# Vision transformer block with patch embedding, attention and routed expert layers

A Trainium2 kernel in raw Bass, and a series of changes to it. Each change is traced through the code, then its result is given.

The kernel embeds eight images as 257 tokens each, runs 16-head attention over every image, and sends each token to experts through 40 slots of 128 rows. Attention runs as turns over the batches: PE makes `scores`, `scores_t` and `weigh`, ACT makes the exponentials and the copies out of PSUM, VectorE makes the row maxima and `normalize`, Pool and ACT make the bfloat16 splits, and SP moves the stacked operands into the two halves of `qs` and `ks`. Work on batch `b + 1` overlaps batch `b`, so many buffers have two halves picked by parity. Every cross-engine order is a counted semaphore; `exp_done`, `pv_done` and `norm_done` start with `PRE` increments that their waits include. In the expert phase Pool gathers rows into `xg` and scatters weighted results into `acc_rows` by accumulating DMA.

## The inputs

The reference program's inputs, by name, type and shape:

~~~text
x: float32 [8, 5, 128, 128]
cls_tok: float32 [1, 1, 256]
L0_tok_W: float32 [320, 256]
L0_tok_gamma: float32 [256]
L0_attn_w_qkv: float32 [768, 256]
L0_attn_w_out: float32 [256, 256]
L0_attn_b_out: float32 [256]
L0_ffn_gamma: float32 [256]
L0_ffn_beta: float32 [256]
L0_ffn_router_w: float32 [8, 256]
L0_ffn_W1: float32 [8, 256, 1024]
L0_ffn_W2: float32 [8, 1024, 256]
~~~

## The kernel

This version passes the check below. Parts that the changes do not touch are left out, as marked.

~~~python
from contextlib import ExitStack
import concourse.bass as bass
import numpy as np
from concourse import mybir
F32 = mybir.dt.float32
BF16 = mybir.dt.bfloat16
I32 = mybir.dt.int32
ALU = mybir.AluOpType
ACT = mybir.ActivationFunctionType
AX = mybir.AxisListType
P = 128
B, C, IMG = 8, 5, 128
PATCH = 8
GRID = IMG // PATCH
D = 256
NTOK = GRID * GRID + 1
ROWS = B * NTOK
HEADS, HD = 16, 16
E, F = 8, 1024
KC = D // P
FT = 107
NFEAT = C * PATCH * PATCH
CUT = [0, FT, NFEAT - FT]
TT = NTOK + 1
KT = TT // 3
BANK = 512
TILES = GRID
GROUPS, GT = 4, 4
EPS = 1e-5
TEMP = 1.5
SLOTS = (2 * ROWS + E * (P - 1)) // P
QPART = [0, 0, 1, 1, 0, 2]
KPART = [0, 1, 0, 1, 2, 0]
SPLIT = HD * len(QPART)
MROWS = 3
LEAD = 8
INIT = 9
PRE = 2
LOADS = 2 * len(QPART)
T_VM, T_DUMMY, T_IDHI, T_IDLO, T_VALID, T_INV, T_DESC, T_J128, T_I128, T_I40, T_RESET = (
    0, 1, 2, 19, 36, 53, 70, 78, 95, 223, 263)
T_END = T_RESET + E * 17
def shape_tables():
    inv = (1.0 / 10000.0 ** (np.arange(0, HD, 2, dtype=np.float32) / np.float32(HD))).astype(np.float32)
    pos = np.minimum(np.arange(TT), NTOK - 1).astype(np.float32)
    ang = (inv[:, None] * pos[None, :]).astype(np.float32)
    lane = np.arange(P) % HD
# ... lines 48 to 66 left out
    tab[:, T_RESET:T_END] = np.tile(np.arange(17) != 0, E)
    return cos, sin, eye, tri, tab
class Steps:
    def __init__(self, eng, sem, apart=None):
        self.eng, self.sem, self.n, self.turn, self.apart = eng, sem, 0, 0, apart
    def done(self, ins, apart=None):
        ins.then_inc(self.sem, 1)
        self.n += 1
        wait(self.eng, self.sem, self.turn + self.n, apart or self.apart)
    def enter(self, turn, per):
        self.turn, self.start, self.per = turn * per, self.n, per
    def leave(self, turns):
        assert self.n - self.start == self.per, (self.n, self.start, self.per)
        self.n, self.turn = self.start + self.per * turns, 0
def wait(eng, sem, value, apart=None):
    if not isinstance(value, int) or value > 0:
        eng.wait_ge(sem, value)
        if apart is not None and not isinstance(value, int):
            eng.sem_inc(apart, 1)
def vit_block(nc, x, cls_tok, tok_w, tok_gamma, w_qkv, w_out, b_out, f_gamma, f_beta, router_w, w1, w2,
# ... lines 87 to 89 left out
    def at(name, shape, dt, offset):
        return nc.alloc_sbuf_tensor_at(name, shape, dt, offset=offset)
    def size(shape, dt):
        n = 1
        for s in shape[1:]:
            n *= s
        return (n * (2 if dt == BF16 else 4) + 31) // 32 * 32
    class Region:
        def __init__(self, start):
            self.end = start
        def add(self, name, shape, dt=F32):
            t = at(name, shape, dt, self.end)
            self.end += size(shape, dt)
            return t
    with ctx:
# ... lines 105 to 191 left out
        E_EARLY = 6
# ... lines 193 to 217 left out
        s_ps = ctx.enter_context(nc.psum_tensor("s_ps", [P, 2 * BANK], F32))
        st_ps = [ctx.enter_context(nc.psum_tensor(f"st_ps{i}", [P, 2 * BANK], F32)) for i in range(2)]
        o_ps = ctx.enter_context(nc.psum_tensor("o_ps", [P, BANK], F32))
        m_ps = ctx.enter_context(nc.psum_tensor("m_ps", [P, BANK], F32))
        bank = [s_ps[:, 0:BANK], s_ps[:, BANK:], st_ps[0][:, 0:BANK], st_ps[0][:, BANK:],
                st_ps[1][:, 0:BANK], st_ps[1][:, BANK:], o_ps[:, :], m_ps[:, :]]
        split_rows = nc.dram_tensor("split_rows", [3, 4, P, TT], BF16).ap()
        xn_rows = nc.dram_tensor("xn_rows", [ROWS, D], F32).ap()
        acc_rows = nc.dram_tensor("acc_rows", [ROWS + P, D], F32).ap()
        def sem(name):
            return ctx.enter_context(nc.semaphore(name))
# ... lines 229 to 248 left out
        zb_ready, v_ready, v_written = sem("zb_ready"), sem("v_ready"), sem("v_written")
        s_ready, s_read, mp_ready, mt_ready, mt_copied = (
            sem("s_ready"), sem("s_read"), sem("mp_ready"), sem("mt_ready"), sem("mt_copied"))
        mrow_in = [sem(f"mrow_in{g}") for g in range(4)]
        st_ready, exp_done, pv_done, norm_done = sem("st_ready"), sem("exp_done"), sem("pv_done"), sem("norm_done")
        bias_added = sem("bias_added")
        oa_ready, op_ready, h1_ready, oa_used = sem("oa_ready"), sem("op_ready"), sem("h1_ready"), None
        stats3, stats4, rstd3, rstd4 = sem("stats3"), sem("stats4"), sem("rstd3"), sem("rstd4")
        base_ready, xn_ready, xn_turned, xnt_ready, lg_ready, lg_read = (
            sem("base_ready"), sem("xn_ready"), sem("xn_turned"), sem("xnt_ready"), sem("lg_ready"), sem("lg_read"))
        xn_out, acc_out = [sem("xn_out0"), sem("xn_out1")], sem("acc_out")
        ro_d, ex_ready, mask_ready, rank_ready, oh_ready, wp_ready, wv_ready, list_ready, route_done = (
            sem("ro_d"), sem("ex_ready"), sem("mask_ready"), sem("rank_ready"), sem("oh_ready"),
            sem("wp_ready"), sem("wv_ready"), sem("list_ready"), sem("route_done"))
        xg_in = [sem("xg_in0"), sem("xg_in1")]
        x_turned, xgt_ready, g1_ready, silu_done, t_ready, ht_ready, g2_ready, y_ready, y_added = (
            sem("x_turned"), sem("xgt_ready"), sem("g1_ready"), sem("silu_done"), sem("t_ready"),
            sem("ht_ready"), sem("g2_ready"), sem("y_ready"), sem("y_added"))
        out_done = sem("out_done")
        TOK_DMAS = 8 + 3 + 3
        RAW_DMAS = 4
        SMALL_DMAS = 6
        zt_b = zt[:, :, :].rearrange("p k (b t) -> p k b t", t=TT)
        zt_grid = zt_b[:, :, :, 1:NTOK].rearrange("p k b (h w) -> p k b h w", w=GRID)
        at_b = attn_t[:, :, :].rearrange("p g (b t) -> p g b t", t=TT)
        at_grid = at_b[:, :, :, 1:NTOK].rearrange("p g b (h w) -> p g b h w", w=GRID)
        def has_s_kind(kind, j):
            return kind != "first" if j < LEAD else kind != "last"
        def s_of(b, j):
            return (b, j + LEAD) if j < LEAD else (b + 1, j - LEAD)
        def misc_uses(b, kind):
            uses = []
# ... lines 281 to 287 left out
        def read_of(use):
            _, what, b, n = use
            s, per = {"p": (rot_in, 4), "v": (v_written, 3), "mt": (mt_copied, 4)}[what]
            return s, b * per + n + 1
        def before(b, kind):
            if kind == "first":
                return (0, "p", 0, 3)
            return (14, "v", b, 2)
        TURNS = [(-1, "first"), (None, "loop"), (B - 2, "short"), (B - 1, "last")]
        def all_turns(eng, body):
            body(-1, 1, "first")
            with eng.Fori(0, (B - 2) // 2, 1) as i:
                for par in range(2):
                    body(2 * i + par, par, "loop")
            body(B - 2, 0, "short")
            body(B - 1, 1, "last")
        def tile_pairs(eng, t0, t1, body):
            if t0 < 2:
                body(t0, t0 % 2)
                body(t0 + 1, (t0 + 1) % 2)
                t0 += 2
            if t0 < t1:
                with eng.Fori(0, (t1 - t0) // 2, 1) as i:
                    body(2 * i + t0, t0 % 2)
                    body(2 * i + (t0 + 1), (t0 + 1) % 2)
        block = ctx.enter_context(nc.Block())
        @block.sync
        def _(sp):
            for b in range(B):
                sp.dma_start(xin[b * GRID:(b + 1) * GRID, :, :, :].rearrange("p (c r) w q -> p c (r w q)", c=C),
                             x[b].rearrange("c (h r) w -> h c (r w)", r=PATCH)).then_inc(tok_in, 16)
            sp.dma_start(wt[:, 0, :], tok_w[0:FT, :]).then_inc(tok_in, 16)
            sp.dma_start(wt[:, 1, :], tok_w[FT:2 * FT, :]).then_inc(tok_in, 16)
            sp.wait_ge(init_done, 1)
            sp.dma_start(wt[1:FT, 2, :], tok_w[2 * FT:NFEAT, :]).then_inc(tok_in, 16)
            w1_v = w1.rearrange("e (k p) f -> p e k f", p=P)
            w2_v = w2.rearrange("e (k p) d -> p e k d", p=P)
            for e in range(E_EARLY):
                sp.dma_start(w1_sb[:, e, :, :], w1_v[:, e, :, :]).then_inc(w_early_in, 16)
            def store_split(bb):
                wait(sp, rot_done, 4 * (bb + 1), apart=sp_passed)
                wait(sp, stack_in, 16 * LOADS * bb)
                sp.dma_start(split_rows.rearrange("r c p t -> p r c t"), parts[:, :, :, :]).then_inc(split_out, 16)
            def load_stack(bb, par, cold):
                wait(sp, split_out, 16 * (bb + 1), apart=sp_passed)
                if not cold:
                    wait(sp, st_ready, HEADS * (bb - 1) + 1)
                    wait(sp, s_ready, HEADS * (bb - 1) + 1)
                for dst, c0, pick in ((qs, 0, QPART), (ks, 2, KPART)):
                    src = split_rows[:, c0:c0 + 2, :, :].rearrange("r c (h i) t -> r i (c h) t", i=HD)
                    for r, part in enumerate(pick):
                        sp.dma_start(dst[r * HD:(r + 1) * HD, par, :, :], src[part]).then_inc(stack_in, 16)
            def max_rows(bb, par, g):
                wait(sp, mt_copied, 4 * bb + g + 1)
                for r in range(MROWS):
                    sp.dma_start(qs[SPLIT + r:SPLIT + r + 1, par, 4 * g:4 * g + 4, :],
                                 mtb[4 * r:4 * r + 4, g % 2, :]).then_inc(mrow_in[g], 16)
            def turn(b, par, kind):
                if kind != "first":
                    max_rows(b, par, 1)
                    if kind != "last":
                        load_stack(b + 1, 1 - par, False)
                    max_rows(b, par, 2)
                    max_rows(b, par, 3)
                if kind != "last":
                    max_rows(b + 1, 1 - par, 0)
                if kind in ("first", "loop"):
                    store_split(b + 2)
            store_split(0)
            load_stack(0, 0, True)
            all_turns(sp, turn)
            sp.wait_ge(norm_done, PRE + 4 * B)
            sp.wait_ge(proj_ready, 4 * B)
            for e in range(E_EARLY, E):
                sp.dma_start(w1_sb[:, e, :, :], w1_v[:, e, :, :]).then_inc(w_late_in, 16)
            for e in range(E):
                sp.dma_start(w2_sb[:, e, :, :], w2_v[:, e, :, :]).then_inc(w_late_in, 16)
            sp.wait_ge(y_added, 16 * SLOTS)
            acc_b = acc_rows[0:TILES * P].rearrange("(w b h) d -> b h w d", w=GRID, b=B)
            for b in range(B):
                sp.dma_start(out[b, 1:NTOK, :].rearrange("(h w) d -> h w d", w=GRID), acc_b[b]).then_inc(out_done, 16)
            sp.dma_start(out[:, 0, :], acc_rows[TILES * P:ROWS, :]).then_inc(out_done, 16)
            sp.wait_ge(out_done, 16 * (B + 1))
        @block.gpsimd
        def _(pool):
            step = Steps(pool, pool_step, apart=pool_passed)
            pool.memset(wt[:, 2, :], 0.0).then_inc(init_done, 1)
            for n, (ap, value) in enumerate(((mv1[:, :, :], 1.0), (mv2[:, :, :], 1.0), (mhalf[:, :], -0.5),
                                             (onesb[:, :], 1.0), (ks[SPLIT:SPLIT + MROWS, :, :, :], 1.0),
                                             (vv[:, :, :, :, HD:32], 1.0), (lgt[:, :, :], 0.0))):
                pool.wait_ge(init_done, n + 1)
# ... lines 379 to 383 left out
            def rstd(mv, rs, t0, t1, p, ready):
                step.done(pool.tensor_scalar(rs[0:p, t0:t1], mv[0:p, t0:t1, 1], EPS, None, ALU.add))
                pool.tensor_tensor(out=rs[0:p, t0:t1], in0=rs[0:p, t0:t1], in1=mhalf[0:p, t0:t1],
                                   op=ALU.pow).then_inc(ready, 1)
# ... lines 388 to 395 left out
            def turn_rot(bb, c):
                wait(pool, rot_in, 4 * bb + c + 1)
                s = c
                step.done(pool.tensor_tensor(out=rot2[:, s, :], in0=rot2[:, s, :], in1=sin[:, :], op=ALU.mult))
                pool.tensor_tensor(out=rot1[:, s, :], in0=rot1[:, s, :], in1=rot2[:, s, :],
                                   op=ALU.add).then_inc(x_ready, 1)
            def rest1(bb, c):
                wait(pool, p1_ready, 4 * bb + c + 1)
                wait(pool, x_ready, 4 * bb + c + 1)
                s = c
                pool.tensor_tensor(out=rot2[:, s, :], in0=rot1[:, s, :], in1=parts[:, 0, c, :],
                                   op=ALU.subtract).then_inc(r_ready, 1)
            def rest2(bb, c):
                wait(pool, p2_ready, 4 * bb + c + 1)
                s = c
                pool.tensor_tensor(out=parts[:, 2, c, :], in0=rot2[:, s, :], in1=parts[:, 1, c, :],
                                   op=ALU.subtract).then_inc(rot_done, 1)
            def max_parts(bb, g):
                s = g % 2
                wait(pool, s_read, HEADS * bb + 4 * g + 4, apart=pool_passed)
                wait(pool, mt_ready, 4 * bb + g - 1, apart=pool_passed)
                step.done(pool.tensor_scalar(mneg[:, s, :, :], mx[:, s, :, :], -1.0, None, ALU.mult))
                step.done(pool.tensor_copy(mpt[:, s, :, 0, :], mneg[:, s, :, :]))
# ... lines 419 to 422 left out
            def copy_z(bb):
                wait(pool, v_ready, 3 * bb, apart=pool_passed)
                pool.tensor_copy(zb[:, :, :], zt_b[:, :, bb, :]).then_inc(zb_ready, 1)
            PER_TURN = 4 + 4 * 4
            def turn(b, par, kind):
                if kind != "first":
                    max_parts(b, 2)
                mids = kind in ("first", "loop")
                if mids:
                    turn_rot(b + 2, 0)
                    turn_rot(b + 2, 1)
                    rest1(b + 2, 0)
                if kind != "first":
                    max_parts(b, 3)
                if mids:
                    rest2(b + 2, 0)
                    turn_rot(b + 2, 2)
                    rest1(b + 2, 1)
                if kind != "last":
                    copy_z(b + 1)
                if mids:
                    rest2(b + 2, 1)
                    turn_rot(b + 2, 3)
                    rest1(b + 2, 2)
                if kind != "last":
                    max_parts(b + 1, 0)
                if mids:
                    rest2(b + 2, 2)
                    rest1(b + 2, 3)
                    rest2(b + 2, 3)
                if kind != "last":
                    max_parts(b + 1, 1)
                if kind == "first":
                    pool.tensor_tensor(out=h_tok[:, 0:TILES, :], in0=h_tok[:, 0:TILES, :],
                                       in1=bout[:, :].unsqueeze(1).to_broadcast([P, TILES, D]),
                                       op=ALU.add).then_inc(bias_added, 1)
                    pool.tensor_tensor(out=h_tok[0:B, 16, :], in0=h_tok[0:B, 16, :], in1=bout[0:B, :],
                                       op=ALU.add).then_inc(bias_added, 1)
# ... lines 461 to 473 left out
            turn(-1, 1, "first")
            with pool.Fori(0, (B - 2) // 2, 1) as i:
                step.enter(i, 2 * PER_TURN)
                for par in range(2):
                    turn(2 * i + par, par, "loop")
                step.leave((B - 2) // 2)
            turn(B - 2, 0, "short")
            turn(B - 1, 1, "last")
# ... lines 482 to 487 left out
                    rstd(mv2, rs2, GT * (g - 1), GT * g, P, rstd4)
            pool.wait_ge(stats4, TILES + 1)
            rstd(mv2, rs2, GT * (GROUPS - 1), TILES + 1, P, rstd4)
            pool.wait_ge(wp_ready, 1)
            for n in (1, 2):
                pool.tensor_tensor(out=vals[:, :, 3 + n, :], in0=vals[:, :, 2, :],
                                   in1=wpart[:, n, :].unsqueeze(2).to_broadcast([P, 34, SLOTS]),
                                   op=ALU.mult).then_inc(wv_ready, 1)
            pool.wait_ge(route_done, 1)
            pool.wait_ge(xn_out[0], 16 * 9)
            pool.wait_ge(xn_out[1], 16 * 8)
            pool.wait_ge(acc_out, 16 * 3)
            def gather(t, par):
                wait(pool, x_turned, t - 1)
                wait(pool, xg_in[par], 8 * (t - par), apart=pool_passed)
                step.done(pool.tensor_copy(g_idx[:, par, :], gid[:, bass.ds(t, 1)]))
                pool.indirect_dma_start(xg[:, par, :], None, xn_rows[:, :],
                                        bass.IndirectOffsetOnAxis(g_idx[:, par, :], 0)).then_inc(xg_in[par], 16)
            def scatter(t, par):
                wait(pool, y_added, 16 * t, apart=pool_passed)
                step.done(pool.tensor_copy(s_idx[:, par, :], sid[:, bass.ds(t, 1)]))
                wait(pool, y_ready, t + 1, apart=pool_passed)
                pool.indirect_dma_start(acc_rows[:, :], bass.IndirectOffsetOnAxis(s_idx[:, par, :], 0),
                                        yb[:, par, :], None, compute_op=ALU.add).then_inc(y_added, 16)
            gather(0, 0)
            gather(1, 1)
            for t in range(2):
                gather(t + 2, t)
                scatter(t, t)
            with pool.Fori(0, (SLOTS - 4) // 2, 1) as i:
                step.enter(i, 4)
                for par in range(2):
                    gather(2 * i + par + 4, par)
                    scatter(2 * i + par + 2, par)
                step.leave((SLOTS - 4) // 2)
            scatter(SLOTS - 2, 0)
            scatter(SLOTS - 1, 1)
        @block.scalar
        def _(act):
            act.dma_start(eye[:, :], eye_in).then_inc(tok_in, 16)
            act.dma_start(gam_t[:, :], tok_gamma.unsqueeze(0).to_broadcast([P, D])).then_inc(tok_in, 16)
            act.dma_start(h_tok[0:B, 16, :], cls_tok[0].to_broadcast([B, D])).then_inc(tok_in, 16)
            act.dma_start(wq_raw[:, :, :], w_qkv.rearrange("(o p) i -> p o i", p=P)).then_inc(raw_in, 16)
            act.dma_start(wo_in[:, :, :], w_out.rearrange("(o p) i -> p o i", p=P)).then_inc(raw_in, 16)
# ... lines 532 to 538 left out
            def copy_x(w, par):
                wait(act, tok_turned, w - 1)
                act.activation(xs[:, par, :].rearrange("p (r q) -> p r q", q=PATCH), xin[:, :, w, :],
                               ACT.Copy).then_inc(xs_ready, 1)
            def copy_h(w, par):
                wait(act, tok_proj, w + 1)
                act.activation(h_tok[:, w, :], bank[2 + par][:, 0:D], ACT.Copy).then_inc(h_raw, 1)
# ... lines 546 to 554 left out
            for g in range(GROUPS):
                if g < GROUPS - 1:
                    tile_pairs(act, GT * g, GT * (g + 1), lambda w, par: (copy_h(w, par), copy_x(w + 2, par)))
                else:
                    for w in range(GT * g, GT * (g + 1)):
                        copy_h(w, w % 2)
# ... lines 561 to 568 left out
            def part1(bb, c):
                wait(act, x_ready, 4 * bb + c + 1)
                if c == 0:
                    wait(act, split_out, 16 * bb)
                act.activation(parts[:, 0, c, :], rot1[:, c, :], ACT.Copy).then_inc(p1_ready, 1)
            def part2(bb, c):
                wait(act, r_ready, 4 * bb + c + 1)
                act.activation(parts[:, 1, c, :], rot2[:, c, :], ACT.Copy).then_inc(p2_ready, 1)
            def copy_v(bb, par, t):
                wait(act, v_ready, 3 * bb + t + 1)
                wait(act, pv_done, PRE + HEADS * (bb - 1))
                dst = vv[:, par, t, :, 0:HD]
                src = m_ps[0:KT, 0:D].rearrange("p (h i) -> p h i", i=HD)
                scale = tab[0:KT, T_VM:T_VM + 1] if t == 2 else 1.0
                act.activation(dst, src, ACT.Copy, scale=scale).then_inc(v_written, 1)
            def copy_mt(bb, g):
                wait(act, mt_ready, 4 * bb + g + 1)
                act.activation(mtb[:, g % 2, :], m_ps[0:12, :].bitcast(BF16)[:, 0:TT], ACT.Copy).then_inc(mt_copied, 1)
            def turn(b, par, kind):
                mids = kind in ("first", "loop")
                for j in range(HEADS):
                    if kind != "first":
                        n = HEADS * b + j
                        wait(act, st_ready, n + 1)
                        wait(act, pv_done, PRE + n - 1)
                        act.activation(pt[0:KT, j % 2, :], st_ps[j % 2][0:KT, 0:3 * TT], ACT.Exp,
                                       scale=1.0 / HD ** 0.5).then_inc(exp_done, 1)
                        if j in (1, 5, 9):
                            copy_mt(b, j // 4 + 1)
                    if mids:
                        if j in (6, 8, 10, 12):
                            part1(b + 2, (j - 6) // 2)
                        if j in (8, 10, 12, 14):
                            part2(b + 2, (j - 8) // 2)
                    if kind != "last":
                        if j == 12:
                            copy_v(b + 1, 1 - par, 0)
                        if j == 13:
                            copy_mt(b + 1, 0)
                            copy_v(b + 1, 1 - par, 1)
                        if j == 14:
                            copy_v(b + 1, 1 - par, 2)
            act.wait_ge(init_done, INIT)
            act.sem_inc(exp_done, PRE)
            for c in range(4):
                part1(0, c)
                part2(0, c)
            all_turns(act, turn)
            def copy_xnt(w, par, p=P):
                wait(act, xn_turned, w + 1)
                act.dma_start(xn_rows[bass.ds(w * P, p), :], xn[0:p, par, :]).then_inc(xn_out[par], 16)
                wait(act, lg_ready, w - 1)
                act.activation(xnt[:, par, :, 0:p], bank[2 + par][:, 0:KC * p].rearrange("p (k q) -> p k q", k=KC),
                               ACT.Copy).then_inc(xnt_ready, 1)
            tile_pairs(act, 0, TILES, copy_xnt)
            copy_xnt(TILES, 0, B)
            act.wait_ge(base_ready, TILES + 1)
            act.dma_start(acc_rows[0:TILES * P].rearrange("(w p) d -> p w d", p=P), h_tok[:, 0:TILES, :]).then_inc(acc_out, 16)
            act.dma_start(acc_rows[TILES * P:ROWS, :], h_tok[0:B, TILES, :]).then_inc(acc_out, 16)
            act.dma_start(acc_rows[ROWS:ROWS + P, :], h_tok[:, 0, :]).then_inc(acc_out, 16)
            act.wait_ge(ro_d, 1)
            act.activation(prob[:, :, :], tmp8[:, :, :], ACT.Exp, scale=1.0 / TEMP).then_inc(ex_ready, 1)
            def copy_xgt(t, par):
                wait(act, x_turned, t + 1)
                act.activation(xgt[:, par, :, :], bank[4][:, 0:D].rearrange("p (k q) -> p k q", k=KC),
                               ACT.Copy).then_inc(xgt_ready, 1)
            def silu(t, par):
                for half in range(2):
                    wait(act, g1_ready, 2 * t + half + 1)
                    wait(act, t_ready, 2 * t - 2)
                    act.activation(hb[:, par, half * BANK:(half + 1) * BANK], bank[half], ACT.Silu).then_inc(silu_done, 1)
# ... lines 640 to 646 left out
        def _(dve):
# ... lines 648 to 670 left out
            def copy_xt(w, par):
                wait(dve, tok_turned, w + 1)
                wait(dve, tok_proj, w - 1)
                dve.tensor_copy(xt[:, par, :, :], bank[par][0:FT, 0:3 * P].rearrange("p (c q) -> p c q", c=3)).then_inc(xt_ready, 1)
            def aggregate(w, par, mv, done, p):
                step.done(dve.bn_aggr(bag[0:p, par, :], bst[0:p, par, :]))
                dve.tensor_copy(mv[0:p, w, :], bag[0:p, par, :]).then_inc(done, 1)
            def stats(w, par, mv, done, p=P):
                step.done(dve.bn_stats(bst[0:p, par, :], h_tok[0:p, w, :]), apart=dve_passed)
                aggregate(w, par, mv, done, p)
            def norm(dst, src, w, mv, rs, p=P):
                return dve.tensor_scalar(dst, src, mv[0:p, w, 0:1], rs[0:p, w:w + 1] if isinstance(w, int)
                                         else rs[0:p, bass.ds(w, 1)], ALU.subtract, ALU.mult)
            def tok_stats(w, par):
                wait(dve, h_raw, w + 1, apart=dve_passed)
                stats(w, par, mv1, stats1)
            def tok_norm(w, par):
                step.done(norm(h_tok[:, w, :], h_tok[:, w, :], w, mv1, rs1))
                step.done(dve.tensor_tensor(out=h_tok[:, w, :], in0=h_tok[:, w, :], in1=gam_t[:, :], op=ALU.mult), apart=dve_passed)
                stats(w, par, mv2, stats2)
            def tok_z(w, par):
                wait(dve, z_turned, w - 1)
                norm(zs[:, par, :], h_tok[:, w, :], w, mv2, rs2).then_inc(z_ready, 1)
# ... lines 694 to 725 left out
            ROTATE = [2 * i + 1 for i in range(8)] + [2 * i for i in range(8)]
            ROTATE = ROTATE + [HD + i for i in ROTATE]
            SUMS = [HD + i for i in range(HD)] * 2
            def rotate(bb, c):
                wait(dve, proj_ready, 4 * bb + c + 1)
                wait(dve, rot_done, 4 * (bb - 1) + c + 1, apart=dve_passed)
                dve.stream_shuffle(rot2[:, c, :], m_ps[:, 0:TT], ROTATE)
                dve.tensor_tensor(out=rot1[:, c, :], in0=m_ps[:, 0:TT], in1=cos[:, :], op=ALU.mult).then_inc(rot_in, 1)
            def maximum(bb, h):
                wait(dve, s_ready, HEADS * bb + h + 1)
                if h % 4 == 0:
                    wait(dve, mp_ready, 4 * bb + h // 4 - 1)
# ... lines 738 to 740 left out
            def normalize(bb, g):
                wait(dve, pv_done, PRE + HEADS * bb + 4 * g + 4)
                step.done(dve.reciprocal(rec[:, :], o_ps[:, 0:TT]), apart=dve_passed)
                step.done(dve.stream_shuffle(shf[:, :], rec[:, :], SUMS))
                dve.tensor_tensor(out=at_b[:, g, bb, :], in0=o_ps[:, 0:TT], in1=shf[:, :], op=ALU.mult).then_inc(norm_done, 1)
            def turn(b, par, kind):
                for j in range(HEADS):
                    if has_s_kind(kind, j):
                        maximum(*s_of(b, j))
                    if kind != "first" and j in (4, 8, 12):
                        normalize(b, j // 4 - 1)
                    if kind in ("first", "loop") and j in (4, 6, 8, 10):
                        rotate(b + 2, (j - 4) // 2)
                if kind != "first":
                    normalize(b, 3)
            dve.wait_ge(small_in, 16 * SMALL_DMAS)
            dve.sem_inc(norm_done, PRE)
            for c in range(4):
                rotate(0, c)
            turn(-1, 1, "first")
            with dve.Fori(0, (B - 2) // 2, 1) as i:
                step.enter(i, 2 * 8)
                for par in range(2):
                    turn(2 * i + par, par, "loop")
                step.leave((B - 2) // 2)
            turn(B - 2, 0, "short")
            turn(B - 1, 1, "last")
            def copy_oa(w, par):
                wait(dve, op_ready, w - 1)
                dve.tensor_copy(oa[:, par, :, :].rearrange("p g (b h) -> p g b h", b=B), at_grid[:, :, :, :, w]).then_inc(oa_ready, 1)
            def residual(w, par, p=P):
                wait(dve, op_ready, w + 1)
                step.done(dve.tensor_tensor(out=h_tok[0:p, w, :], in0=bank[par][0:p, 0:D], in1=h_tok[0:p, w, :], op=ALU.add), apart=dve_passed)
                step.done(dve.bn_stats(bst[0:p, par, :], h_tok[0:p, w, :]), apart=dve_passed)
                aggregate(w, par, mv1, stats3, p)
            def norm_u(w, par, p=P):
                step.done(norm(ut[0:p, par, :], h_tok[0:p, w, :], w, mv1, rs1, p), apart=dve_passed)
                step.done(dve.bn_stats(bst[0:p, par, :], ut[0:p, par, :]), apart=dve_passed)
                aggregate(w, par, mv2, stats4, p)
            def norm_x(w, par, p=P):
                wait(dve, xn_turned, w - 1)
                wait(dve, xn_out[par], 8 * (w - par))
                step.done(norm(ut[0:p, par, :], h_tok[0:p, w, :], w, mv1, rs1, p))
                step.done(norm(xn[0:p, par, :], ut[0:p, par, :], w, mv2, rs2, p))
                dve.tensor_tensor(out=h_tok[0:p, w, :], in0=h_tok[0:p, w, :], in1=ut[0:p, par, :], op=ALU.add).then_inc(base_ready, 1)
                step.done(dve.tensor_tensor(out=xn[0:p, par, :], in0=xn[0:p, par, :], in1=gam_f[0:p, :], op=ALU.mult))
                dve.tensor_tensor(out=xn[0:p, par, :], in0=xn[0:p, par, :], in1=bet_f[0:p, :], op=ALU.add).then_inc(xn_ready, 1)
            def copy_lg(w, par, p=P):
                wait(dve, lg_ready, w + 1)
                dve.tensor_copy(lgt[0:p, w, :], bank[4 + par][0:p, 0:E]).then_inc(lg_read, 1)
            def norm_xl(w, par):
                norm_x(w, par)
                copy_lg(w - 1, 1 - par)
            dve.wait_ge(norm_done, PRE + 4 * B)
            dve.wait_ge(bias_added, 2)
            copy_oa(0, 0)
            for g in range(GROUPS + 2):
                if g < GROUPS - 1:
                    loop(g, lambda w, par: (copy_oa(w + 1, 1 - par), residual(w, par)), 3)
                elif g == GROUPS - 1:
                    for w in range(GT * g, GT * (g + 1)):
                        if w + 1 < TILES:
                            copy_oa(w + 1, 1 - w % 2)
                        else:
                            wait(dve, op_ready, TILES - 1)
                            dve.tensor_copy(oa[:, 0, :, 0:B], at_b[:, :, :, 0]).then_inc(oa_ready, 1)
# ... lines 807 to 813 left out
                if g >= 2:
                    dve.wait_ge(rstd4, g - 1)
                    if g == 2:
# ... lines 817 to 819 left out
                        norm_xl(3, 1)
                    else:
                        loop(g - 2, norm_xl, 3)
            norm_x(TILES, 0, B)
            copy_lg(TILES - 1, 1)
            copy_lg(TILES, 0, B)
            def b17(ap):
                return ap.unsqueeze(2).to_broadcast([P, 17, E])
# ... lines 828 to 876 left out
            def b34(ap, n):
                return ap.unsqueeze(2).to_broadcast([P, 34, n])
            dve.tensor_tensor(out=vals[:, :, 2, :], in0=b34(poaf[:, :], SLOTS),
                              in1=tab[:, T_I40:T_I40 + SLOTS].unsqueeze(1).to_broadcast([P, 34, SLOTS]),
                              op=ALU.is_equal).then_inc(wp_ready, 1)
            dve.wait_ge(wp_ready, 1)
            for k in range(2):
                for n, t0 in ((0, T_IDHI), (1, T_IDLO)):
                    dve.tensor_tensor(out=vals[:, 17 * k:17 * k + 17, n, :], in0=vals[:, 17 * k:17 * k + 17, 2, :],
                                      in1=tab[:, t0:t0 + 17].unsqueeze(2).to_broadcast([P, 17, SLOTS]), op=ALU.mult)
            dve.tensor_tensor(out=vals[:, :, 3, :], in0=vals[:, :, 2, :], in1=b34(wpart[:, 0, :], SLOTS), op=ALU.mult)
            dve.wait_ge(xn_out[0], 16 * 9)
            dve.wait_ge(xn_out[1], 16 * 8)
            dve.tensor_tensor(out=ohp[:, :, :], in0=b34(popf[:, :], P),
                              in1=tab[:, T_I128:T_I128 + P].unsqueeze(1).to_broadcast([P, 34, P]),
                              op=ALU.is_equal).then_inc(oh_ready, 1)
            step.done(dve.tensor_tensor(out=ecmp[:, :, :], in0=ntl[0:1, 1:2, :].to_broadcast([1, SLOTS, E]),
                                        in1=tab[0:1, T_I40:T_I40 + SLOTS].unsqueeze(2).to_broadcast([1, SLOTS, E]), op=ALU.is_le))
            step.done(dve.tensor_reduce(out=esum[:, :], in_=ecmp[:, :, :], op=ALU.add, axis=AX.X))
            step.done(dve.tensor_scalar(eid[:, :], esum[:, :], float(E - 1), None, ALU.min))
            dve.wait_ge(list_ready, 1)
            step.done(dve.tensor_copy(lst[:, :, :], bank[2][:, 0:6 * SLOTS].rearrange("p (v s) -> p v s", v=6)))
# ... lines 899 to 913 left out
            def scale_y(t, par):
                wait(dve, g2_ready, t + 1)
                wait(dve, y_added, 16 * (t - 1))
                dve.tensor_scalar(yb[:, par, :], bank[5 + par][:, 0:D], lwt[:, bass.ds(t, 1)], None, ALU.mult).then_inc(y_ready, 1)
            dve.wait_ge(route_done, 1)
            tile_pairs(dve, 0, SLOTS, lambda t, par: (copy_ht(t, par), scale_y(t, par)))
        @block.tensor
        def _(pe):
            def mm(out_, lhs, rhs, start, stop):
                return pe.matmul(out_, lhs, rhs, start=start, stop=stop)
# ... lines 924 to 980 left out
            def wide(ps, lhs, rhs):
                for t in range(3):
                    l = lhs(t)
                    if t == 1:
                        a = BANK - TT
                        mm(ps[0:KT, TT:BANK], l, rhs[:, 0:a], True, True)
                        mm(ps[0:KT, BANK:2 * TT], l, rhs[:, a:TT], True, True)
                    else:
                        last = mm(ps[0:KT, t * TT:(t + 1) * TT], l, rhs, True, True)
                return last
            def scores(bb, par, h):
                if h == 0:
                    wait(pe, stack_in, 16 * LOADS * (bb + 1))
                wait(pe, s_read, HEADS * bb + h)
                wide(s_ps, lambda t: qs[0:SPLIT, par, h, t * KT:(t + 1) * KT], ks[0:SPLIT, par, h, :]).then_inc(s_ready, 1)
            def scores_t(bb, par, h):
                if h % 4 == 0:
                    wait(pe, mrow_in[h // 4], 16 * MROWS * (bb + 1))
                wait(pe, exp_done, PRE + HEADS * bb + h - 1)
                wide(st_ps[h % 2], lambda t: ks[0:SPLIT + MROWS, par, h, t * KT:(t + 1) * KT],
                     qs[0:SPLIT + MROWS, par, h, :]).then_inc(st_ready, 1)
            def weigh(bb, par, h):
                wait(pe, exp_done, PRE + HEADS * bb + h + 1)
                if h == 0:
                    wait(pe, v_written, 3 * (bb + 1))
                if h % 4 == 0:
                    wait(pe, norm_done, PRE + 4 * bb + h // 4)
                r0 = 32 * (h % 4)
                for t in range(3):
                    last = mm(o_ps[r0:r0 + 32, 0:TT], vv[:, par, t, h, :], pt[0:KT, h % 2, t * TT:(t + 1) * TT], t == 0, t == 2)
                last.then_inc(pv_done, 1)
            def misc(use, prev):
                _, what, bb, n_ = use
                s_, v_ = read_of(prev)
                wait(pe, s_, v_)
                if what == "p":
# ... lines 1017 to 1019 left out
                elif what == "v":
# ... lines 1021 to 1023 left out
                    last.then_inc(v_ready, 1)
                else:
                    wait(pe, mp_ready, 4 * bb + n_ + 1)
                    dst = m_ps[0:12, :].bitcast(BF16)
# ... lines 1028 to 1031 left out
            def turn(b, par, kind):
                uses = misc_uses(b, kind)
                prev = before(b, kind)
                for j in range(HEADS):
                    if has_s_kind(kind, j):
                        bb, h = s_of(b, j)
                        scores(bb, par if j < LEAD else 1 - par, h)
                    if kind != "first":
                        scores_t(b, par, j)
                        if j > 0:
                            weigh(b, par, j - 1)
                    for use in uses:
                        if int(use[0]) == j:
                            misc(use, prev)
                            prev = use
                if kind != "first":
                    weigh(b, par, HEADS - 1)
            pe.wait_ge(zt_done, 1)
            prev = None
            for c in range(4):
                use = (0, "p", 0, c)
                if prev is None:
# ... lines 1054 to 1056 left out
                    last.then_inc(proj_ready, 1)
                else:
                    misc(use, prev)
                prev = use
            pe.wait_ge(init_done, INIT)
            pe.sem_inc(pv_done, PRE)
            all_turns(pe, turn)
            def out_project(w, par, p=P):
# ... lines 1065 to 1069 left out
            def turn_xn(w, par, p=P):
                wait(pe, xn_ready, w + 1)
                wait(pe, xnt_ready, w - 1)
                for k in range(KC):
                    last = pe.transpose(bank[2 + par][:, k * p:(k + 1) * p], xn[0:p, par, k * P:(k + 1) * P], eye[0:p, 0:p])
                last.then_inc(xn_turned, 1)
            def logits(w, par, p=P):
                wait(pe, xnt_ready, w + 1)
                wait(pe, lg_read, w - 1)
                for k in range(KC):
                    last = mm(bank[4 + par][0:p, 0:E], xnt[:, par, k, 0:p], r_t[:, k, :], k == 0, k == KC - 1)
                last.then_inc(lg_ready, 1)
            pe.wait_ge(norm_done, PRE + 4 * B)
            for g in range(GROUPS):
                tile_pairs(pe, GT * g, GT * (g + 1), out_project)
                if g == GROUPS - 1:
                    out_project(TILES, 0, B)
                if g >= 2:
                    tile_pairs(pe, GT * (g - 2), GT * (g - 1), lambda w, par: (turn_xn(w, par), logits(w, par)))
            tile_pairs(pe, GT * 2, GT * 4, lambda w, par: (turn_xn(w, par), logits(w, par)))
            turn_xn(TILES, 0, B)
            logits(TILES, 0, B)
            pe.wait_ge(mask_ready, 1)
            flat = mask[:, :, :].rearrange("p t e -> p (t e)")
            mm(bank[0][:, 0:17 * E], trib[:, :], flat, True, True).then_inc(rank_ready, 1)
            mm(bank[1][:, 0:17 * E], onesb[:, :], flat, True, True).then_inc(rank_ready, 1)
            pe.wait_ge(oh_ready, 1)
            pe.wait_ge(wv_ready, 2)
            for c in range(34):
                last = mm(bank[2][:, 0:6 * SLOTS], ohp[:, c, :], vals[:, c, :, :].rearrange("p v s -> p (v s)"), c == 0, c == 33)
            last.then_inc(list_ready, 1)
            def turn_g(t, par):
                wait(pe, xg_in[par], 8 * (t - par) + 16)
                wait(pe, xgt_ready, t)
                for k in range(KC):
                    last = pe.transpose(bank[4][:, k * P:(k + 1) * P], xg[:, par, k * P:(k + 1) * P], eye[:, :])
                last.then_inc(x_turned, 1)
            def gemm1(t, par, half, e):
                if half == 0:
                    wait(pe, xgt_ready, t + 1)
                wait(pe, silu_done, 2 * t - 1 + half)
                for k in range(KC):
# ... lines 1112 to 1128 left out
            def expert(t):
                return pe.value_load(eid[0:1, bass.ds(t, 1)], min_val=0, max_val=E - 1)
            pe.wait_ge(route_done, 1)
            pe.wait_ge(w_early_in, 16 * E_EARLY)
# ... lines 1133 to 1150 left out
def kernel(x, cls_tok, L0_tok_W, L0_tok_gamma, L0_attn_w_qkv, L0_attn_w_out, L0_attn_b_out, L0_ffn_gamma,
# ... lines 1152 to 1160 left out
    args = {k: nc.dram_tensor(k, v.shape, mybir.dt.from_np(v.dtype), kind="ExternalInput").ap() for k, v in data.items()}
    args["out"] = nc.dram_tensor("out", (B, NTOK, D), F32, kind="ExternalOutput").ap()
# ... lines 1163 to 1166 left out
~~~

## The check

Each version is built for the chip and then run in the instruction-level simulator with its race detector on. The run must end, and the outputs must be finite and agree with the reference within bounds. A version can fail by a data race (a PSUM bank conflict among them), a semaphore race, a deadlock, NaN or inf, wrong values, a read of memory that it has not written, or a refusal by the build. The simulator fills memory that was never written with NaN and refuses most reads of bytes that still belong to an earlier tile.

## Change 1, to the kernel above

~~~diff
--- before.py
+++ after.py
@@ -35,7 +35,7 @@
 MROWS = 3
 LEAD = 8
 INIT = 9
-PRE = 2
+PRE = 1
 LOADS = 2 * len(QPART)
 T_VM, T_DUMMY, T_IDHI, T_IDLO, T_VALID, T_INV, T_DESC, T_J128, T_I128, T_I40, T_RESET = (
     0, 1, 2, 19, 36, 53, 70, 78, 95, 223, 263)
@@ -331,8 +331,8 @@
             def load_stack(bb, par, cold):
                 wait(sp, split_out, 16 * (bb + 1), apart=sp_passed)
                 if not cold:
-                    wait(sp, st_ready, HEADS * (bb - 1) + 1)
-                    wait(sp, s_ready, HEADS * (bb - 1) + 1)
+                    wait(sp, st_ready, HEADS * (bb - 1))
+                    wait(sp, s_ready, HEADS * (bb - 1))
                 for dst, c0, pick in ((qs, 0, QPART), (ks, 2, KPART)):
                     src = split_rows[:, c0:c0 + 2, :, :].rearrange("r c (h i) t -> r i (c h) t", i=HD)
                     for r, part in enumerate(pick):
@@ -356,7 +356,7 @@
             store_split(0)
             load_stack(0, 0, True)
             all_turns(sp, turn)
-            sp.wait_ge(norm_done, PRE + 4 * B)
+            sp.wait_ge(norm_done, 4 * B)
             sp.wait_ge(proj_ready, 4 * B)
             for e in range(E_EARLY, E):
                 sp.dma_start(w1_sb[:, e, :, :], w1_v[:, e, :, :]).then_inc(w_late_in, 16)
@@ -511,15 +511,12 @@
                                         yb[:, par, :], None, compute_op=ALU.add).then_inc(y_added, 16)
             gather(0, 0)
             gather(1, 1)
-            for t in range(2):
-                gather(t + 2, t)
-                scatter(t, t)
-            with pool.Fori(0, (SLOTS - 4) // 2, 1) as i:
+            with pool.Fori(0, (SLOTS - 2) // 2, 1) as i:
                 step.enter(i, 4)
                 for par in range(2):
-                    gather(2 * i + par + 4, par)
-                    scatter(2 * i + par + 2, par)
-                step.leave((SLOTS - 4) // 2)
+                    gather(2 * i + par + 2, par)
+                    scatter(2 * i + par, par)
+                step.leave((SLOTS - 2) // 2)
             scatter(SLOTS - 2, 0)
             scatter(SLOTS - 1, 1)
         @block.scalar
@@ -583,6 +580,10 @@
                 act.activation(dst, src, ACT.Copy, scale=scale).then_inc(v_written, 1)
             def copy_mt(bb, g):
                 wait(act, mt_ready, 4 * bb + g + 1)
+                if g >= 2:
+                    wait(act, mrow_in[g - 2], 16 * MROWS * (bb + 1))
+                else:
+                    wait(act, mrow_in[g + 2], 16 * MROWS * bb)
                 act.activation(mtb[:, g % 2, :], m_ps[0:12, :].bitcast(BF16)[:, 0:TT], ACT.Copy).then_inc(mt_copied, 1)
             def turn(b, par, kind):
                 mids = kind in ("first", "loop")
@@ -754,7 +755,6 @@
                 if kind != "first":
                     normalize(b, 3)
             dve.wait_ge(small_in, 16 * SMALL_DMAS)
-            dve.sem_inc(norm_done, PRE)
             for c in range(4):
                 rotate(0, c)
             turn(-1, 1, "first")
@@ -1004,7 +1004,7 @@
                 if h == 0:
                     wait(pe, v_written, 3 * (bb + 1))
                 if h % 4 == 0:
-                    wait(pe, norm_done, PRE + 4 * bb + h // 4)
+                    wait(pe, norm_done, 4 * bb + h // 4)
                 r0 = 32 * (h % 4)
                 for t in range(3):
                     last = mm(o_ps[r0:r0 + 32, 0:TT], vv[:, par, t, h, :], pt[0:KT, h % 2, t * TT:(t + 1) * TT], t == 0, t == 2)
@@ -1079,7 +1079,7 @@
                 for k in range(KC):
                     last = mm(bank[4 + par][0:p, 0:E], xnt[:, par, k, 0:p], r_t[:, k, :], k == 0, k == KC - 1)
                 last.then_inc(lg_ready, 1)
-            pe.wait_ge(norm_done, PRE + 4 * B)
+            pe.wait_ge(norm_done, 4 * B)
             for g in range(GROUPS):
                 tile_pairs(pe, GT * g, GT * (g + 1), out_project)
                 if g == GROUPS - 1:
~~~

The change lowers `PRE`, drops the initial increment of `norm_done` and restates several waits on it, lowers two `load_stack` thresholds, folds the peeled gather and scatter turns into the loop, and adds `mrow_in` waits to `copy_mt`. Two things are to be checked: whether `qs` and `ks` are fully read before `load_stack` refills them, and whether every engine's wait on `norm_done` asks for a count that `normalize` reaches.

`scores` and `scores_t` of batch `bb` read half `bb % 2` of `qs` and `ks`, and each call adds 1 to `s_ready` or `st_ready` on the last matmul of `wide`. `load_stack(bb, ...)` refills the half that batch `bb - 2` used. Batches 0 to `bb - 2` make `HEADS * (bb - 1)` increments on each semaphore, and the Trainium skill's page "TensorE: Matmul & The Clock Gate" states that matmuls complete in program order. The lowered counts cover every reader.

`normalize` adds 1 to `norm_done` four times in each of turns 0 to 7, so without the `sem_inc` the count ends at 32. SP, `weigh` and PE's final wait now ask for at most `4 * B` = 32. VectorE's own line `dve.wait_ge(norm_done, PRE + 4 * B)` is untouched and asks for 1 + 32 = 33.

All 32 increments precede that line in VectorE's own stream, so nothing can raise the count. `norm_x` never posts `xn_ready`, `turn_xn` never posts `xn_turned`, `copy_xnt` on ACT stays parked, and SP never sees `y_added` reach 16 * 40.

Verdict: it deadlocks.

Result: the version deadlocked.

~~~text
DeadlockException: Deadlock detected!
simulate(): machine quiescent with 49 timeline(s) still parked — deadlock:
  core 0 I-1001: parked on DeviceAcquire { device: Engine { engine: Pool, component: WAIT_STAGE }, role: OTHER, parts: DeviceParts { mask: 65535, mode: 0 } }
  core 0 I-1003: parked on DeviceAcquire { device: Engine { engine: Pool, component: WAIT_STAGE }, role: OTHER, parts: DeviceParts { mask: 65535, mode: 0 } }
  core 0 I-1005: parked on DeviceAcquire { device: Engine { engine: Pool, component: WAIT_STAGE }, role: OTHER, parts: DeviceParts { mask: 65535, mode: 0 } }
  core 0 I-1007: parked on DeviceAcquire { device: Engine { engine: Pool, component: WAIT_STAGE }, role: OTHER, parts: DeviceParts { mask: 65535, mode: 0 } }
[cut]
~~~

## Change 2, to the kernel above

~~~diff
--- before.py
+++ after.py
@@ -331,8 +331,8 @@
             def load_stack(bb, par, cold):
                 wait(sp, split_out, 16 * (bb + 1), apart=sp_passed)
                 if not cold:
-                    wait(sp, st_ready, HEADS * (bb - 1) + 1)
-                    wait(sp, s_ready, HEADS * (bb - 1) + 1)
+                    wait(sp, st_ready, HEADS * (bb - 1))
+                    wait(sp, s_ready, HEADS * (bb - 1))
                 for dst, c0, pick in ((qs, 0, QPART), (ks, 2, KPART)):
                     src = split_rows[:, c0:c0 + 2, :, :].rearrange("r c (h i) t -> r i (c h) t", i=HD)
                     for r, part in enumerate(pick):
~~~

The change lowers by one the counts of `st_ready` and `s_ready` for which `load_stack` waits before it refills a half of `qs` and `ks`. Two things are to be checked: whether every matmul that reads the half being refilled has finished at the new counts, and whether all `stack_in` increments of one `load_stack` have landed before the next one starts.

`turn(b, par, kind)` on SP calls `load_stack(b + 1, 1 - par, False)`, and half `1 - par` last held batch `b - 1`. Its readers are the 16 `scores` and 16 `scores_t` calls of that batch. Each call puts its increment on the last matmul that `wide` issues, and PE completes matmuls in program order. After batches 0 to `b - 1`, `s_ready` and `st_ready` have each received 16 * b increments, which is `HEADS * (bb - 1)` for `bb = b + 1`. The dropped 1 stood for head 0 of batch `b`, which reads the other half. For `bb = 1` the count is 0, and half 1 has had no reader.

One `load_stack` issues `LOADS` = 12 transfers, each adding 16 to `stack_in`. `store_split(bb)` waits for `16 * LOADS * bb`, the transfers of loads 0 to `bb - 1`, before it issues the store that brings `split_out` to `16 * (bb + 1)`. `load_stack(bb, ...)` waits for exactly that count, so two loads are never in flight together.

Verdict: it passes the check.

Result: the version passed the check.

## Change 3, on top of change 2

~~~diff
--- before.py
+++ after.py
@@ -35,7 +35,7 @@
 MROWS = 3
 LEAD = 8
 INIT = 9
-PRE = 2
+PRE = 1
 LOADS = 2 * len(QPART)
 T_VM, T_DUMMY, T_IDHI, T_IDLO, T_VALID, T_INV, T_DESC, T_J128, T_I128, T_I40, T_RESET = (
     0, 1, 2, 19, 36, 53, 70, 78, 95, 223, 263)
@@ -356,7 +356,7 @@
             store_split(0)
             load_stack(0, 0, True)
             all_turns(sp, turn)
-            sp.wait_ge(norm_done, PRE + 4 * B)
+            sp.wait_ge(norm_done, 4 * B)
             sp.wait_ge(proj_ready, 4 * B)
             for e in range(E_EARLY, E):
                 sp.dma_start(w1_sb[:, e, :, :], w1_v[:, e, :, :]).then_inc(w_late_in, 16)
@@ -511,15 +511,12 @@
                                         yb[:, par, :], None, compute_op=ALU.add).then_inc(y_added, 16)
             gather(0, 0)
             gather(1, 1)
-            for t in range(2):
-                gather(t + 2, t)
-                scatter(t, t)
-            with pool.Fori(0, (SLOTS - 4) // 2, 1) as i:
+            with pool.Fori(0, (SLOTS - 2) // 2, 1) as i:
                 step.enter(i, 4)
                 for par in range(2):
-                    gather(2 * i + par + 4, par)
-                    scatter(2 * i + par + 2, par)
-                step.leave((SLOTS - 4) // 2)
+                    gather(2 * i + par + 2, par)
+                    scatter(2 * i + par, par)
+                step.leave((SLOTS - 2) // 2)
             scatter(SLOTS - 2, 0)
             scatter(SLOTS - 1, 1)
         @block.scalar
@@ -754,7 +751,6 @@
                 if kind != "first":
                     normalize(b, 3)
             dve.wait_ge(small_in, 16 * SMALL_DMAS)
-            dve.sem_inc(norm_done, PRE)
             for c in range(4):
                 rotate(0, c)
             turn(-1, 1, "first")
@@ -791,7 +787,7 @@
             def norm_xl(w, par):
                 norm_x(w, par)
                 copy_lg(w - 1, 1 - par)
-            dve.wait_ge(norm_done, PRE + 4 * B)
+            dve.wait_ge(norm_done, 4 * B)
             dve.wait_ge(bias_added, 2)
             copy_oa(0, 0)
             for g in range(GROUPS + 2):
@@ -1004,7 +1000,7 @@
                 if h == 0:
                     wait(pe, v_written, 3 * (bb + 1))
                 if h % 4 == 0:
-                    wait(pe, norm_done, PRE + 4 * bb + h // 4)
+                    wait(pe, norm_done, 4 * bb + h // 4)
                 r0 = 32 * (h % 4)
                 for t in range(3):
                     last = mm(o_ps[r0:r0 + 32, 0:TT], vv[:, par, t, h, :], pt[0:KT, h % 2, t * TT:(t + 1) * TT], t == 0, t == 2)
@@ -1079,7 +1075,7 @@
                 for k in range(KC):
                     last = mm(bank[4 + par][0:p, 0:E], xnt[:, par, k, 0:p], r_t[:, k, :], k == 0, k == KC - 1)
                 last.then_inc(lg_ready, 1)
-            pe.wait_ge(norm_done, PRE + 4 * B)
+            pe.wait_ge(norm_done, 4 * B)
             for g in range(GROUPS):
                 tile_pairs(pe, GT * g, GT * (g + 1), out_project)
                 if g == GROUPS - 1:
~~~

The change sets `PRE` to 1, removes the initial increment of `norm_done` and takes `PRE` out of its waits, and folds the peeled gather and scatter turns into the loop. Two things are to be checked: whether every wait on `norm_done` matches the number of `normalize` calls it stands for, and whether the loop visits each slot once with waits that protect `xg` and `acc_rows` from its first turn.

`normalize(bb, g)` reads `o_ps` and adds 1 to `norm_done`, four times per batch, so `4 * bb + g` calls come before group `g` of batch `bb`. `weigh` at `h = 4 * g` starts overwriting `o_ps` and waits for `4 * bb + h // 4`, the same number; for the first group it is 0. The final waits on SP, VectorE and PE ask for 4 * 8 = 32, all the calls. `PRE` still starts `exp_done` and `pv_done`, whose waits carry the same `PRE`, so both sides drop by 1; the smallest that a loop forms, `PRE + n - 1`, becomes 0.

`SLOTS` is (4112 + 1016) // 128 = 40, and the loop makes 19 trips. `gather` takes slots 2 to 39 after 0 and 1, and `scatter` takes 0 to 37 before 38 and 39. Each trip has the four `step.done` calls of `step.enter(i, 4)`. `gather(2, 0)` waits for `x_turned` >= 1 and `xg_in[0]` >= 16, so `turn_g(0, ...)` has read `xg[:, 0, :]`. `scatter(t, ...)` waits for `y_added` >= 16 * t, so accumulating transfers into `acc_rows` never overlap.

Verdict: it passes the check.

Result: the version passed the check.

## Change 4, to the kernel above

~~~diff
--- before.py
+++ after.py
@@ -583,6 +583,10 @@
                 act.activation(dst, src, ACT.Copy, scale=scale).then_inc(v_written, 1)
             def copy_mt(bb, g):
                 wait(act, mt_ready, 4 * bb + g + 1)
+                if g >= 2:
+                    wait(act, mrow_in[g - 2], 16 * MROWS * (bb + 1))
+                else:
+                    wait(act, mrow_in[g + 2], 16 * MROWS * bb)
                 act.activation(mtb[:, g % 2, :], m_ps[0:12, :].bitcast(BF16)[:, 0:TT], ACT.Copy).then_inc(mt_copied, 1)
             def turn(b, par, kind):
                 mids = kind in ("first", "loop")
~~~

The change makes `copy_mt` wait on an `mrow_in` semaphore before it overwrites a half of `mtb`. Two things are to be checked: whether the transfers that each new wait names can complete without anything that ACT does only after that wait, and whether the chosen semaphore and count stand for the last `max_rows` transfers that read `mtb[:, g % 2, :]`.

ACT calls `copy_mt(b, 1)`, `copy_mt(b, 2)` and `copy_mt(b, 3)` at j = 1, 5 and 9 of turn `b`, and `copy_mt(b + 1, 0)` at j = 13. Just before, except in turn -1, its Exp of head j waited for `st_ready` >= 16 * b + j + 1. By these four points, in that order, PE has passed the `mrow_in` waits of `scores_t`: index 3 for 48 * b at head 12 of batch `b - 1`, and indices 0, 1 and 2 for 48 * (b + 1) at heads 0, 4 and 8 of batch `b`. These are the four new counts, so each is met when ACT arrives. For batch 0 the counts on indices 2 and 3 are 0.

`mtb` has two halves, and `copy_mt(bb, g)` overwrites group `g - 2` of the same batch or group `g + 2` of batch `bb - 1`. `max_rows` reads a group with three transfers, 48 counts per batch on `mrow_in[g]`, so the counts name those readers. Further transfers on that semaphore wait for an `mt_copied` that ACT posts after this copy, since the Trainium skill's page "PSUM — Partial Sum Buffer" calls ScalarE's queue strict FIFO.

Verdict: it passes the check.

Result: the version passed the check.

## Change 5, on top of change 3

~~~diff
--- before.py
+++ after.py
@@ -256,11 +256,11 @@
         stats3, stats4, rstd3, rstd4 = sem("stats3"), sem("stats4"), sem("rstd3"), sem("rstd4")
         base_ready, xn_ready, xn_turned, xnt_ready, lg_ready, lg_read = (
             sem("base_ready"), sem("xn_ready"), sem("xn_turned"), sem("xnt_ready"), sem("lg_ready"), sem("lg_read"))
-        xn_out, acc_out = [sem("xn_out0"), sem("xn_out1")], sem("acc_out")
+        xn_out, acc_out = sem("xn_out"), sem("acc_out")
         ro_d, ex_ready, mask_ready, rank_ready, oh_ready, wp_ready, wv_ready, list_ready, route_done = (
             sem("ro_d"), sem("ex_ready"), sem("mask_ready"), sem("rank_ready"), sem("oh_ready"),
             sem("wp_ready"), sem("wv_ready"), sem("list_ready"), sem("route_done"))
-        xg_in = [sem("xg_in0"), sem("xg_in1")]
+        xg_in = sem("xg_in")
         x_turned, xgt_ready, g1_ready, silu_done, t_ready, ht_ready, g2_ready, y_ready, y_added = (
             sem("x_turned"), sem("xgt_ready"), sem("g1_ready"), sem("silu_done"), sem("t_ready"),
             sem("ht_ready"), sem("g2_ready"), sem("y_ready"), sem("y_added"))
@@ -494,15 +494,14 @@
                                    in1=wpart[:, n, :].unsqueeze(2).to_broadcast([P, 34, SLOTS]),
                                    op=ALU.mult).then_inc(wv_ready, 1)
             pool.wait_ge(route_done, 1)
-            pool.wait_ge(xn_out[0], 16 * 9)
-            pool.wait_ge(xn_out[1], 16 * 8)
+            pool.wait_ge(xn_out, 16 * 17)
             pool.wait_ge(acc_out, 16 * 3)
             def gather(t, par):
                 wait(pool, x_turned, t - 1)
-                wait(pool, xg_in[par], 8 * (t - par), apart=pool_passed)
+                wait(pool, xg_in, 16 * (t - 1), apart=pool_passed)
                 step.done(pool.tensor_copy(g_idx[:, par, :], gid[:, bass.ds(t, 1)]))
                 pool.indirect_dma_start(xg[:, par, :], None, xn_rows[:, :],
-                                        bass.IndirectOffsetOnAxis(g_idx[:, par, :], 0)).then_inc(xg_in[par], 16)
+                                        bass.IndirectOffsetOnAxis(g_idx[:, par, :], 0)).then_inc(xg_in, 16)
             def scatter(t, par):
                 wait(pool, y_added, 16 * t, apart=pool_passed)
                 step.done(pool.tensor_copy(s_idx[:, par, :], sid[:, bass.ds(t, 1)]))
@@ -580,6 +579,10 @@
                 act.activation(dst, src, ACT.Copy, scale=scale).then_inc(v_written, 1)
             def copy_mt(bb, g):
                 wait(act, mt_ready, 4 * bb + g + 1)
+                if g >= 2:
+                    wait(act, mrow_in[g - 2], 16 * MROWS * (bb + 1))
+                else:
+                    wait(act, mrow_in[g + 2], 16 * MROWS * bb)
                 act.activation(mtb[:, g % 2, :], m_ps[0:12, :].bitcast(BF16)[:, 0:TT], ACT.Copy).then_inc(mt_copied, 1)
             def turn(b, par, kind):
                 mids = kind in ("first", "loop")
@@ -613,7 +616,7 @@
             all_turns(act, turn)
             def copy_xnt(w, par, p=P):
                 wait(act, xn_turned, w + 1)
-                act.dma_start(xn_rows[bass.ds(w * P, p), :], xn[0:p, par, :]).then_inc(xn_out[par], 16)
+                act.dma_start(xn_rows[bass.ds(w * P, p), :], xn[0:p, par, :]).then_inc(xn_out, 16)
                 wait(act, lg_ready, w - 1)
                 act.activation(xnt[:, par, :, 0:p], bank[2 + par][:, 0:KC * p].rearrange("p (k q) -> p k q", k=KC),
                                ACT.Copy).then_inc(xnt_ready, 1)
@@ -775,7 +778,7 @@
                 aggregate(w, par, mv2, stats4, p)
             def norm_x(w, par, p=P):
                 wait(dve, xn_turned, w - 1)
-                wait(dve, xn_out[par], 8 * (w - par))
+                wait(dve, xn_out, 16 * (w - 1))
                 step.done(norm(ut[0:p, par, :], h_tok[0:p, w, :], w, mv1, rs1, p))
                 step.done(norm(xn[0:p, par, :], ut[0:p, par, :], w, mv2, rs2, p))
                 dve.tensor_tensor(out=h_tok[0:p, w, :], in0=h_tok[0:p, w, :], in1=ut[0:p, par, :], op=ALU.add).then_inc(base_ready, 1)
@@ -881,8 +884,6 @@
                     dve.tensor_tensor(out=vals[:, 17 * k:17 * k + 17, n, :], in0=vals[:, 17 * k:17 * k + 17, 2, :],
                                       in1=tab[:, t0:t0 + 17].unsqueeze(2).to_broadcast([P, 17, SLOTS]), op=ALU.mult)
             dve.tensor_tensor(out=vals[:, :, 3, :], in0=vals[:, :, 2, :], in1=b34(wpart[:, 0, :], SLOTS), op=ALU.mult)
-            dve.wait_ge(xn_out[0], 16 * 9)
-            dve.wait_ge(xn_out[1], 16 * 8)
             dve.tensor_tensor(out=ohp[:, :, :], in0=b34(popf[:, :], P),
                               in1=tab[:, T_I128:T_I128 + P].unsqueeze(1).to_broadcast([P, 34, P]),
                               op=ALU.is_equal).then_inc(oh_ready, 1)
@@ -1095,7 +1096,7 @@
                 last = mm(bank[2][:, 0:6 * SLOTS], ohp[:, c, :], vals[:, c, :, :].rearrange("p v s -> p (v s)"), c == 0, c == 33)
             last.then_inc(list_ready, 1)
             def turn_g(t, par):
-                wait(pe, xg_in[par], 8 * (t - par) + 16)
+                wait(pe, xg_in, 16 * (t + 1))
                 wait(pe, xgt_ready, t)
                 for k in range(KC):
                     last = pe.transpose(bank[4][:, k * P:(k + 1) * P], xg[:, par, k * P:(k + 1) * P], eye[:, :])
~~~

The change replaces the paired `xn_out` and `xg_in` semaphores with one each, drops two `xn_out` waits ahead of the `ohp` write, and adds `mrow_in` waits to `copy_mt`. Two things are to be checked: whether each count of `xn_out` and `xg_in` proves that the particular transfer it stands for has landed, and whether the `ohp` write stays ordered after the stores that read `xn`.

`copy_xnt(w, par)` issues on ACT one store of `xn[0:p, par, :]`, which adds 16 to `xn_out`, and it waits for no earlier store. `norm_x(2, 0)` overwrites `xn[0:p, 0, :]` and waits for `xn_out` >= 16 * (2 - 1) = 16, meant as store 0. Its other wait on another engine is `xn_turned` >= 1. `norm_x(1, 1)` has already posted `xn_ready`, so `turn_xn(1, ...)` and store 1 can be under way.

The Trainium skill's page "DMA: Bandwidth & Descriptors" states that two transfers in flight on one semaphore can fill each other's count. Eight engines that have finished both stores make 16 while the other eight still owe store 0, so `norm_x(2, 0)` can overwrite rows being read. `xg_in` has the same fault: `turn_g(0, ...)` waits for 16 with gathers 0 and 1 both in flight. Pool reaches its gathers only after `xn_out` >= 272, so `xn_out` is met first.

Ahead of `ohp`, VectorE keeps only the count of `norm_x(16, ...)`, 16 * 15 = 240 of 272. That leaves two stores uncovered, later in VectorE's stream than `norm_x(2, 0)`.

Verdict: it fails with a semaphore race.

Result: the version failed with a semaphore race.

~~~text
SemaphoreRace: Activation (I-1877) increments semaphore 167:xn_out from 16 to 32 and is not ordered after DVE (I-3599)'s wait for it >= 16, which can be met by Activation (I-1874) (incremented it to 16) and also by this update: on hardware the wait may pass after either.
~~~

## Change 6, on top of change 4

~~~diff
--- before.py
+++ after.py
@@ -35,7 +35,7 @@
 MROWS = 3
 LEAD = 8
 INIT = 9
-PRE = 2
+PRE = 1
 LOADS = 2 * len(QPART)
 T_VM, T_DUMMY, T_IDHI, T_IDLO, T_VALID, T_INV, T_DESC, T_J128, T_I128, T_I40, T_RESET = (
     0, 1, 2, 19, 36, 53, 70, 78, 95, 223, 263)
@@ -331,8 +331,8 @@
             def load_stack(bb, par, cold):
                 wait(sp, split_out, 16 * (bb + 1), apart=sp_passed)
                 if not cold:
-                    wait(sp, st_ready, HEADS * (bb - 1) + 1)
-                    wait(sp, s_ready, HEADS * (bb - 1) + 1)
+                    wait(sp, st_ready, HEADS * (bb - 1))
+                    wait(sp, s_ready, HEADS * (bb - 1))
                 for dst, c0, pick in ((qs, 0, QPART), (ks, 2, KPART)):
                     src = split_rows[:, c0:c0 + 2, :, :].rearrange("r c (h i) t -> r i (c h) t", i=HD)
                     for r, part in enumerate(pick):
@@ -356,7 +356,7 @@
             store_split(0)
             load_stack(0, 0, True)
             all_turns(sp, turn)
-            sp.wait_ge(norm_done, PRE + 4 * B)
+            sp.wait_ge(norm_done, 4 * B)
             sp.wait_ge(proj_ready, 4 * B)
             for e in range(E_EARLY, E):
                 sp.dma_start(w1_sb[:, e, :, :], w1_v[:, e, :, :]).then_inc(w_late_in, 16)
@@ -758,7 +758,6 @@
                 if kind != "first":
                     normalize(b, 3)
             dve.wait_ge(small_in, 16 * SMALL_DMAS)
-            dve.sem_inc(norm_done, PRE)
             for c in range(4):
                 rotate(0, c)
             turn(-1, 1, "first")
@@ -795,7 +794,7 @@
             def norm_xl(w, par):
                 norm_x(w, par)
                 copy_lg(w - 1, 1 - par)
-            dve.wait_ge(norm_done, PRE + 4 * B)
+            dve.wait_ge(norm_done, 4 * B)
             dve.wait_ge(bias_added, 2)
             copy_oa(0, 0)
             for g in range(GROUPS + 2):
@@ -1008,7 +1007,7 @@
                 if h == 0:
                     wait(pe, v_written, 3 * (bb + 1))
                 if h % 4 == 0:
-                    wait(pe, norm_done, PRE + 4 * bb + h // 4)
+                    wait(pe, norm_done, 4 * bb + h // 4)
                 r0 = 32 * (h % 4)
                 for t in range(3):
                     last = mm(o_ps[r0:r0 + 32, 0:TT], vv[:, par, t, h, :], pt[0:KT, h % 2, t * TT:(t + 1) * TT], t == 0, t == 2)
@@ -1083,7 +1082,7 @@
                 for k in range(KC):
                     last = mm(bank[4 + par][0:p, 0:E], xnt[:, par, k, 0:p], r_t[:, k, :], k == 0, k == KC - 1)
                 last.then_inc(lg_ready, 1)
-            pe.wait_ge(norm_done, PRE + 4 * B)
+            pe.wait_ge(norm_done, 4 * B)
             for g in range(GROUPS):
                 tile_pairs(pe, GT * g, GT * (g + 1), out_project)
                 if g == GROUPS - 1:
~~~

The change sets `PRE` to 1, removes the initial increment of `norm_done` and takes `PRE` out of its waits, and lowers by one two thresholds in `load_stack`. Two things are to be checked: whether every wait on `norm_done` asks for exactly the `normalize` calls it depends on, and whether the half of `qs` and `ks` that `load_stack` refills has no reader left at the new counts.

`normalize(bb, g)` waits for the four heads of its group in `pv_done`, reads `o_ps[:, 0:TT]`, and adds 1 to `norm_done`. VectorE makes these calls in order, four per batch, so the count is `4 * bb + g` once every call before group `g` of batch `bb` is done. `weigh` waits for `4 * bb + h // 4` at heads 0, 4, 8 and 12, just that number, before PE writes the bank again. The waits on SP, VectorE and PE for `4 * B` = 32 equal the total. The increments of `exp_done` and `pv_done` by `PRE` remain, and their waits contain the same `PRE`; the smallest that a loop forms, `PRE + n - 1` at head 0 of batch 0, is now 0.

`load_stack(bb, ...)` writes the half of `qs` and `ks` last read for batch `bb - 2`. PE adds 1 to `s_ready` per `scores` and 1 to `st_ready` per `scores_t`, on the last matmul of the call, and matmuls complete in program order. Batches 0 to `bb - 2` hold `bb - 1` times 16 calls of each kind, which is `HEADS * (bb - 1)`. Batch `bb - 1` reads the other half.

Verdict: it passes the check.

Result: the version passed the check.

## Change 7, to the kernel above

~~~diff
--- before.py
+++ after.py
@@ -754,7 +754,6 @@
                 if kind != "first":
                     normalize(b, 3)
             dve.wait_ge(small_in, 16 * SMALL_DMAS)
-            dve.sem_inc(norm_done, PRE)
             for c in range(4):
                 rotate(0, c)
             turn(-1, 1, "first")
~~~

The change removes the increment of `norm_done` by `PRE` that VectorE made before its first `rotate`, and leaves every wait on that semaphore as written. Two things are to be checked: whether the final waits for `PRE + 4 * B` can be met by the increments that remain, and whether the first `weigh` can pass its wait on `norm_done` before any `normalize` has run.

`normalize` runs for four groups in each of turns 0 to 7 and adds 1 to `norm_done` each time, 32 in all. SP, VectorE and PE wait after the turns for `PRE + 4 * B` = 2 + 32 = 34. With the `sem_inc` gone those waits cannot be met, but they stand behind all the turns, and PE stops earlier.

In turn 0 at j = 1, PE calls `weigh(0, 0, 0)`, which waits for `norm_done` >= `PRE` + 0 + 0 = 2, and the count is 0. VectorE calls `normalize(0, 0)` only at j = 4 of that turn. PE issued `scores` for heads 0 to 7 in the first turn and for heads 8 and 9 at j = 0 and 1, so `s_ready` ends at 10.

At j = 2 VectorE calls `maximum(0, 10)`, which waits for `s_ready` >= 11. The `scores` call of head 10 is at PE's j = 2, behind the parked `weigh`. PE waits for VectorE's `norm_done` and VectorE waits for PE's `s_ready`, so neither moves. `normalize(0, 0)` would itself need `pv_done` >= 6, which only four `weigh` calls can give.

Verdict: it deadlocks.

Result: the version deadlocked.

~~~text
DeadlockException: Deadlock detected!
simulate(): machine quiescent with 19 timeline(s) still parked — deadlock:
  Core 0: DVE waits for PE, PE waits for DVE.
  The program has branches, so an instruction said to be still to come may never run.
  Core 0: DVE is stuck at I-2806 (TensorReduce, kernel.py:738): s_ready (Sem140) is 10 and must be >= 11. PE I-4742 (Matmult, kernel.py:922) adds 1 on each pass of its loop, and PE is stuck in that loop at I-4780; 55 more instructions would add to it.
  Core 0: PE is stuck at I-4780 (Matmult, kernel.py:922): norm_done (Sem152) is 0 and must be >= 2. DVE I-2832 (TensorTensor, kernel.py:745) would add 1, but comes 13 instructions after I-2806, where DVE is stuck; 15 more instructions would add to it.
[cut]
~~~
